# A change to a kernel

A Trainium2 kernel in raw Bass. Each change is traced through the code before it is run; then its result is given, and at the end why.

## The inputs

From the reference program:

~~~python
kernel_name = 'mk_xattn_seq_d1_seqx_r4_5ea32c'
_drawn_inputs = setup_inputs
def setup_inputs(seed: int=0):
    np.random.seed(seed)
    _w = jnp.asarray
    def _rec_inputs():
        import jax
        import jax.numpy as jnp
        _rk = jax.random.key(seed)
        x = -0.000125 + 0.9999 * jax.random.normal(jax.random.fold_in(_rk, 1), (32, 128, 1024), jnp.float32)
        _lenS = 128 - jax.random.randint(jax.random.fold_in(_rk, 7), (32,), 0, max(1, 128 // 4) + 1, jnp.int32)
        _lenS2 = 128 - jax.random.randint(jax.random.fold_in(_rk, 8), (32,), 0, max(1, 128 // 4) + 1, jnp.int32)
        _ctx_4096P = jax.random.normal(jax.random.fold_in(_rk, 11), (32, 16, 1024), jnp.float32)
        _ctx_4096c = jax.random.dirichlet(jax.random.fold_in(_rk, 511), 0.3 * jnp.ones((16,), jnp.float32), (32, 128))
        _ctx_4096t = jnp.einsum('bsk,bkd->bsd', _ctx_4096c, _ctx_4096P)
        _ctx_4096t = _ctx_4096t * jax.lax.rsqrt(jnp.mean(jnp.square(_ctx_4096t)) + 1e-12) * 0.953939
        ctx_4096 = -1.52775e-05 + 0.999936 * (_ctx_4096t + 0.3 * jax.random.normal(jax.random.fold_in(_rk, 611), (32, 128, 1024), jnp.float32))
        return (x, ctx_4096)
    x, ctx_4096 = _rec_inputs()
    def _L0_xattn_setup():
        import jax, jax.numpy as jnp
        import numpy as np
        NUM_HEADS = 8
        EPS = 1e-05
        def _conv1x1(W, b, t):
            return jnp.einsum('oc,bcl->bol', W, t) + b[None, :, None]
        key = jax.random.key(seed)
        ks = jax.random.split(key, 12)
        B, C, E, L = (16, 128, 128, 1024)
        s = lambda k, shape, sc=1.0: jax.random.normal(k, shape, dtype=jnp.float32) * sc
        return {'x': s(ks[0], (B, E, L)), 'y': s(ks[1], (B, C, L)), 'Wq': s(ks[2], (E, C), 0.02), 'bq': jnp.zeros((E,), jnp.float32), 'Wk': s(ks[3], (E, C), 0.02), 'bk': jnp.zeros((E,), jnp.float32), 'Wv': s(ks[4], (E, E), 0.02), 'bv': jnp.zeros((E,), jnp.float32), 'Wo': s(ks[5], (E, E), 0.02), 'bo': jnp.zeros((E,), jnp.float32), 'gn_w': jnp.ones((E,), jnp.float32), 'gn_b': jnp.zeros((E,), jnp.float32)}
    _L0_xattn_all = _L0_xattn_setup()
    _L0_xattn_in = {k: v for k, v in _L0_xattn_all.items() if k in ('Wq', 'bq', 'Wk', 'bk', 'Wv', 'bv', 'Wo', 'bo', 'gn_w', 'gn_b')}
    del _L0_xattn_all
    return {'x': x, 'ctx_4096': ctx_4096, 'L0_xattn_Wq': _L0_xattn_in['Wq'], 'L0_xattn_bq': _L0_xattn_in['bq'], 'L0_xattn_Wk': _L0_xattn_in['Wk'], 'L0_xattn_bk': _L0_xattn_in['bk'], 'L0_xattn_Wv': _L0_xattn_in['Wv'], 'L0_xattn_bv': _L0_xattn_in['bv'], 'L0_xattn_Wo': _L0_xattn_in['Wo'], 'L0_xattn_bo': _L0_xattn_in['bo'], 'L0_xattn_gn_w': _L0_xattn_in['gn_w'], 'L0_xattn_gn_b': _L0_xattn_in['gn_b']}
def setup_inputs(seed=0):
    import zlib
    import numpy as np
    out = dict(_drawn_inputs(seed))
    spreads = {'L0_xattn_bq': (0.0, 0.575),
     'L0_xattn_bk': (0.0, 0.575),
     'L0_xattn_bv': (0.0, 0.678),
     'L0_xattn_bo': (0.0, 0.1),
     'L0_xattn_gn_w': (1.0, 0.2),
     'L0_xattn_gn_b': (0.0, 0.1)}
    factors = {'ctx_4096': 4.089, 'L0_xattn_Wq': 2.903, 'L0_xattn_Wk': 2.724}
    for name, (base, spread) in spreads.items():
        noise = np.random.default_rng([zlib.crc32(name.encode()), seed]).standard_normal(out[name].shape)
        drawn = base * np.exp(spread * noise) if base else spread * noise
        out[name] = jnp.asarray(drawn.astype(out[name].dtype))
    for name, factor in factors.items():
        out[name] = (out[name] * factor).astype(out[name].dtype)
    return out
~~~

## The kernel

This version passes the check below.

~~~python
from contextlib import ExitStack
import concourse.bass as bass
from concourse import mybir
ALU = mybir.AluOpType
ACT = mybir.ActivationFunctionType
F32 = mybir.dt.float32
F32R = mybir.dt.float32r
HEADS = 8
EPS = 1e-5
OFF_HEAD = 1e30
SLOTS = 4
LAGS = 5
EARLY = 2
WARM_UP = 8
FILL = 1
def xattn_groupnorm_kernel(nc, x, yT, weights, biases, columns, out):
    B, E, L = x.shape
    C = yT.shape[2]
    P = 128
    assert E == P and C == P and L % (4 * P) == 0 and B % SLOTS == 0
    DH = E // HEADS
    CH = L // P
    HALF = L // 2
    HCH = CH // 2
    HL = 2 * C + 2
    SCALE = float(E) ** -0.5
    with ExitStack() as ctx:
        def sb(name, shape, dt=F32):
            return ctx.enter_context(nc.sbuf_tensor(name, shape, dt))
        def ps(name, shape, dt=F32):
            return ctx.enter_context(nc.psum_tensor(name, shape, dt))
        def sem(name):
            return ctx.enter_context(nc.semaphore(name))
        y_sb = sb("y_sb", [P, SLOTS, CH, C])
        x_sb = sb("x_sb", [P, SLOTS, L])
        out_sb = sb("out_sb", [P, SLOTS, L])
        hl_sb = sb("hl_sb", [P, SLOTS, CH, HL], F32R)
        lsuma = sb("lsuma", [P, CH // 4, C])
        lsumb = sb("lsumb", [P, CH // 4, C])
        lsum2 = sb("lsum2", [P, CH // 4, C])
        lsum = sb("lsum", [P, 2, C], F32R)
        b2_sb = sb("b2_sb", [P, 2, C], F32R)
        g_sb = sb("g_sb", [P, 2, C])
        s_sb = sb("s_sb", [P, 2])
        p_sb = sb("p_sb", [P, 2, E])
        sbk_sb = sb("sbk_sb", [P, 2, E])
        sc_sb = sb("sc_sb", [P, 2, E])
        a_sb = sb("a_sb", [P, 2, E])
        r_sb = sb("r_sb", [P, 2, E])
        m_sb = sb("m_sb", [P, 2, E + 1])
        smin = sb("smin", [P, 2])
        zsum = sb("zsum", [P, 2])
        zinv = sb("zinv", [P, 2])
        bn = sb("bn", [P, 2, 2, 6])
        mv = sb("mv", [P, 2, 2])
        colsum = sb("colsum", [P, 2])
        st_in = sb("st_in", [P, 2, 3])
        cp = sb("cp", [P, 2])
        nvar = sb("nvar", [P, 2])
        veps = sb("veps", [P, 2])
        rstd = sb("rstd", [P, 2])
        wshift = sb("wshift", [P, 2])
        gain = sb("gain", [P, 3])
        shift = sb("shift", [P, 3])
        w_in = sb("w_in", [P, 4, P])
        wkT, woT, wv = w_in[:, 1, :], w_in[:, 2, :], w_in[:, 3, :]
        wqT = sb("wqT", [P, P])
        ident = sb("ident", [P, P + 1])
        ident_r = sb("ident_r", [P, P], F32R)
        onesn = sb("onesn", [P, P])
        ones_r = sb("ones_r", [P, 2], F32R)
        mask = sb("mask", [P, HEADS, DH])
        diag = sb("diag", [P, 2, E])
        bqB = sb("bqB", [P, E])
        bkB = sb("bkB", [P, E])
        bq_col = sb("bq_col", [P, 1])
        k0 = sb("k0", [P, E])
        cols = sb("cols", [P, 6])
        bq_raw, bk_raw, bv, bo, gn_w, gn_b = cols[:, 0:1], cols[:, 1:2], cols[:, 2:3], cols[:, 3:4], cols[:, 4:5], cols[:, 5:6]
        nhalf = sb("nhalf", [P, 1])
        warm = sb("warm", [P, 1])
        g_ps = ps("g_ps", [P, 512])
        ps_ps = ps("ps_ps", [P, 4, P])
        rm_ps = ps("rm_ps", [P, 512])
        st_ps = ps("st_ps", [P, 512])
        o_ps = ps("o_ps", [P, 2, L])
        row_ps = rm_ps[:, 0:2 * E].rearrange("p (v e) -> p v e", v=2)
        p_ps, sc_ps, r_ps, m_ps = ps_ps[:, 0, :], ps_ps[:, 1, :], rm_ps[:, 0:P], rm_ps[:, 256:256 + E + 1]
        s_ps = g_ps[:, 2 * C:2 * C + 1]
        early_ps = st_ps[:, 4:4 + 2 * EARLY]
        o_last = [g_ps[:, :], ps_ps[:, :, :].rearrange("p a b -> p (a b)")]
        y_in = [sem(f"y_in{k}") for k in range(SLOTS)]
        x_in = [sem(f"x_in{k}") for k in range(SLOTS)]
        out_done = [sem(f"out_done{k}") for k in range(SLOTS)]
        w_loaded = sem("w_loaded")
        c_loaded = sem("c_loaded")
        const_pool = sem("const_pool")
        const_dve = sem("const_dve")
        rows_ready = sem("rows_ready")
        bq_copied = sem("bq_copied")
        bk_copied = sem("bk_copied")
        wq_scaled = sem("wq_scaled")
        k0_ready = sem("k0_ready")
        h_ready = sem("h_ready")
        l_ready = sem("l_ready")
        lsuma_ready = sem("lsuma_ready")
        lsumb_ready = sem("lsumb_ready")
        lsum2_ready = sem("lsum2_ready")
        lsum_ready = sem("lsum_ready")
        hl_ready = sem("hl_ready")
        b2_copied = sem("b2_copied")
        g_ready = sem("g_ready")
        g_copied = sem("g_copied")
        s_copied = sem("s_copied")
        p_ready = sem("p_ready")
        p_copied = sem("p_copied")
        sbk_ready = sem("sbk_ready")
        sc_ready = sem("sc_ready")
        smin_ready = sem("smin_ready")
        exp_done = sem("exp_done")
        zinv_ready = sem("zinv_ready")
        a_ready = sem("a_ready")
        r_ready = sem("r_ready")
        r_copied = sem("r_copied")
        m_ready = sem("m_ready")
        m_copied = sem("m_copied")
        o_ready = sem("o_ready")
        bn_done = sem("bn_done")
        mv_ready = sem("mv_ready")
        pivot_ready = sem("pivot_ready")
        dev_ready = sem("dev_ready")
        q_ready = sem("q_ready")
        st_ready = sem("st_ready")
        nvar_ready = sem("nvar_ready")
        veps_ready = sem("veps_ready")
        rstd_ready = sem("rstd_ready")
        wshift_ready = sem("wshift_ready")
        affine_ready = sem("affine_ready")
        affine_dve = sem("affine_dve")
        normed = sem("normed")
        normed_dve = sem("normed_dve")
        LAST = B - 1
        def live(b):
            return 0 <= b < B
        def loads(b):
            return 16 * (b // SLOTS + 1)
        def batch(dram, b):
            return dram[bass.ds(b, 1)].rearrange("a p l -> p (a l)")
        def half_of(half):
            return slice(half * HALF, (half + 1) * HALF)
        def o_half(b, half):
            return o_last[half] if b == LAST else o_ps[:, b % 2, half_of(half)]
        block = ctx.enter_context(nc.Block())
        @block.sync
        def _(sp):
            def load_y(b):
                if not live(b):
                    return
                if b >= SLOTS:
                    sp.wait_ge(l_ready, 2 * (b - SLOTS + 1))
                sp.dma_start(y_sb[:, b % SLOTS, :, :].rearrange("p j c -> p (j c)"),
                             yT[bass.ds(b, 1)].rearrange("a (p j) c -> p (a j c)", p=P)).then_inc(y_in[b % SLOTS], 16)
            def load_x(b):
                if not live(b):
                    return
                if b >= SLOTS:
                    sp.wait_ge(o_ready, 2 * (b - SLOTS + 1))
                sp.dma_start(x_sb[:, b % SLOTS, :], batch(x, b)).then_inc(x_in[b % SLOTS], 16)
            def store(b):
                if not live(b):
                    return
                if b == LAST:
                    sp.wait_ge(normed_dve, 1)
                    sp.dma_start(batch(out, b)[:, half_of(1)], out_sb[:, b % SLOTS, half_of(1)]).then_inc(out_done[b % SLOTS], 16)
                    return
                sp.wait_ge(normed, b + 1)
                sp.dma_start(batch(out, b), out_sb[:, b % SLOTS, :]).then_inc(out_done[b % SLOTS], 16)
            for b in range(SLOTS):
                load_y(b)
            for t in range(B + LAGS):
                if t >= 1:
                    load_y(t + SLOTS - 1)
                load_x(t)
                store(t - 5)
            for k in range(SLOTS):
                sp.wait_ge(out_done[k], 16 * (B // SLOTS + (k == LAST % SLOTS)))
        @block.gpsimd
        def _(pool):
            nc.gpsimd.memset(nhalf[:, :], -0.5).then_inc(const_pool, 1)
            nc.gpsimd.memset(ident[:, 0:P], 0.0).then_inc(const_pool, 1)
            nc.gpsimd.memset(mask[:, :, :], 0.0).then_inc(const_pool, 1)
            pool.wait_ge(const_pool, 3)
            nc.gpsimd.affine_select(out=ident[:, 0:P], in_=ident[:, 0:P], compare_op=ALU.not_equal, fill=1.0,
                                    base=0, pattern=[[-1, P]], channel_multiplier=1).then_inc(const_pool, 1)
            nc.gpsimd.affine_select(out=mask[:, :, :], in_=mask[:, :, :], compare_op=ALU.is_ge, fill=OFF_HEAD,
                                    base=0, pattern=[[-DH, HEADS], [0, DH]], channel_multiplier=1).then_inc(const_pool, 1)
            pool.wait_ge(const_pool, 5)
            nc.gpsimd.affine_select(out=mask[:, :, :], in_=mask[:, :, :], compare_op=ALU.is_ge, fill=OFF_HEAD,
                                    base=DH - 1, pattern=[[DH, HEADS], [0, DH]], channel_multiplier=-1).then_inc(const_pool, 1)
            def low(b, half):
                return hl_sb[:, b % SLOTS, half * HCH:(half + 1) * HCH, C:2 * C].bitcast(F32)
            def fold_first(b):
                if not EARLY <= b < B:
                    return
                n = b - EARLY
                pool.wait_ge(l_ready, 2 * b + 1)
                if n >= 1:
                    pool.wait_ge(lsum2_ready, n)
                part = low(b, 0)
                nc.gpsimd.tensor_tensor(lsuma[:, :, :], part[:, 0:HCH // 2, :], part[:, HCH // 2:HCH, :],
                                        ALU.add).then_inc(lsuma_ready, 1)
            def fold_second(b):
                if not EARLY <= b < B:
                    return
                n = b - EARLY
                pool.wait_ge(l_ready, 2 * b + 2)
                if n >= 1:
                    pool.wait_ge(lsum2_ready, n)
                part = low(b, 1)
                nc.gpsimd.tensor_tensor(lsumb[:, :, :], part[:, 0:HCH // 2, :], part[:, HCH // 2:HCH, :],
                                        ALU.add).then_inc(lsumb_ready, 1)
            def fold_sum(b):
                if not EARLY <= b < B:
                    return
                n = b - EARLY
                pool.wait_ge(lsuma_ready, n + 1)
                pool.wait_ge(lsumb_ready, n + 1)
                if n >= 1:
                    pool.wait_ge(lsum_ready, n)
                nc.gpsimd.tensor_tensor(lsum2[:, :, :], lsuma[:, :, :], lsumb[:, :, :], ALU.add).then_inc(lsum2_ready, 1)
            def fold_last(b):
                if not EARLY <= b < B:
                    return
                n = b - EARLY
                pool.wait_ge(lsum2_ready, n + 1)
                if n >= 2:
                    pool.wait_ge(g_ready, b - 1)
                nc.gpsimd.tensor_tensor(lsum[:, b % 2, :], lsum2[:, 0, :], lsum2[:, 1, :], ALU.add).then_inc(lsum_ready, 1)
            def inverse_deviation(b):
                if not live(b):
                    return
                pool.wait_ge(veps_ready, b + 1)
                if b >= 2:
                    pool.wait_ge(affine_ready, b - 1)
                nc.gpsimd.tensor_tensor(rstd[:, b % 2:b % 2 + 1], veps[:, b % 2:b % 2 + 1], nhalf[:, :], ALU.pow).then_inc(rstd_ready, 1)
            for t in range(B + LAGS):
                inverse_deviation(t - 5)
                fold_second(t - 1)
                fold_sum(t - 1)
                fold_last(t - 1)
                fold_first(t)
        @block.scalar
        def _(act):
            act.wait_ge(const_pool, 1)
            nc.scalar.activation(warm[:, :], nhalf[:, :], ACT.Exp)
            act.dma_start(cols[:, :], columns).then_inc(c_loaded, 16)
            act.dma_start(w_in[:, :, :].rearrange("p w c -> p (w c)"), weights).then_inc(w_loaded, 16)
            def round_half(b, half):
                if not live(b):
                    return
                if half == 0:
                    act.wait_ge(y_in[b % SLOTS], loads(b))
                    if b >= SLOTS:
                        act.wait_ge(g_ready, b - SLOTS + 1)
                chunks = slice(half * HCH, (half + 1) * HCH)
                nc.scalar.copy(hl_sb[:, b % SLOTS, chunks, 0:C], y_sb[:, b % SLOTS, chunks, :]).then_inc(h_ready, 1)
            def bias_rows():
                act.wait_ge(rows_ready, 1)
                nc.scalar.copy(bqB[:, :], row_ps[:, 0, :]).then_inc(bq_copied, 1)
                nc.scalar.copy(bkB[:, :], row_ps[:, 1, :]).then_inc(bk_copied, 1)
            def copy_cross(b):
                if not live(b):
                    return
                act.wait_ge(hl_ready, b + 1)
                if b >= 2:
                    act.wait_ge(g_copied, b - 1)
                nc.scalar.copy(b2_sb[:, b % 2, :], g_ps[:, C:2 * C]).then_inc(b2_copied, 1)
            def scale_bk(b):
                if not live(b):
                    return
                if b == 0:
                    act.wait_ge(bk_copied, 1)
                act.wait_ge(s_copied, b + 1)
                if b >= 2:
                    act.wait_ge(sc_ready, b - 1)
                nc.scalar.mul(sbk_sb[:, b % 2, :], bkB[:, :], s_sb[:, b % 2:b % 2 + 1]).then_inc(sbk_ready, 1)
            def exponential(b):
                if not live(b):
                    return
                act.wait_ge(smin_ready, b + 1)
                if b >= 2:
                    act.wait_ge(r_ready, b - 1)
                nc.scalar.activation(a_sb[:, b % 2, :], sc_sb[:, b % 2, :], ACT.Exp, bias=smin[:, b % 2:b % 2 + 1], scale=-1.0,
                                     accum_out=zsum[:, b % 2:b % 2 + 1]).then_inc(exp_done, 1)
            def normalise(b):
                if not live(b):
                    return
                act.wait_ge(zinv_ready, b + 1)
                nc.scalar.mul(a_sb[:, b % 2, :], a_sb[:, b % 2, :], zinv[:, b % 2:b % 2 + 1]).then_inc(a_ready, 1)
            def copy_r(b):
                if not live(b):
                    return
                act.wait_ge(r_ready, b + 1)
                if b >= 2:
                    act.wait_ge(m_ready, b - 1)
                nc.scalar.copy(r_sb[:, b % 2, :], r_ps).then_inc(r_copied, 1)
            def gain_and_shift(b):
                if not 0 <= b < LAST:
                    return
                if b == 0:
                    act.wait_ge(c_loaded, 16)
                act.wait_ge(rstd_ready, b + 1)
                nc.scalar.mul(gain[:, b % 2:b % 2 + 1], gn_w, rstd[:, b % 2:b % 2 + 1])
                act.wait_ge(wshift_ready, b + 1)
                nc.scalar.activation(shift[:, b % 2:b % 2 + 1], wshift[:, b % 2:b % 2 + 1], ACT.Identity,
                                     bias=gn_b, scale=rstd[:, b % 2:b % 2 + 1]).then_inc(affine_ready, 1)
            def output(b):
                if not live(b):
                    return
                if b >= SLOTS:
                    act.wait_ge(out_done[b % SLOTS], loads(b - SLOTS))
                if b == LAST:
                    act.wait_ge(affine_dve, 1)
                    nc.scalar.activation(out_sb[:, b % SLOTS, half_of(0)], o_half(b, 0), ACT.Identity,
                                         bias=shift[:, 2:3], scale=gain[:, 2:3]).then_inc(normed, 1)
                    act.wait_ge(normed, B)
                    act.dma_start(batch(out, b)[:, half_of(0)], out_sb[:, b % SLOTS, half_of(0)]).then_inc(out_done[b % SLOTS], 16)
                    return
                act.wait_ge(affine_ready, b + 1)
                nc.scalar.activation(out_sb[:, b % SLOTS, :], o_ps[:, b % 2, :], ACT.Identity,
                                     bias=shift[:, b % 2:b % 2 + 1], scale=gain[:, b % 2:b % 2 + 1]).then_inc(normed, 1)
            for t in range(B + LAGS):
                exponential(t - 3)
                normalise(t - 3)
                gain_and_shift(t - 5)
                scale_bk(t - 2)
                copy_r(t - 3)
                round_half(t, 0)
                output(t - 5)
                if t == 0:
                    round_half(0, 1)
                    bias_rows()
                if t == 1:
                    round_half(1, 1)
                copy_cross(t - 1)
                if t > 1:
                    round_half(t, 1)
        @block.vector
        def _(dve):
            nc.vector.memset(onesn[:, :], -1.0 / E).then_inc(const_dve, 1)
            nc.vector.memset(ones_r[:, :].bitcast(F32), 1.0).then_inc(const_dve, 1)
            nc.vector.memset(hl_sb[:, :, :, 2 * C:HL].bitcast(F32), 1.0).then_inc(const_dve, 1)
            dve.wait_ge(const_pool, 6)
            nc.vector.tensor_copy(ident_r[:, :], ident[:, 0:P]).then_inc(const_dve, 1)
            dve.wait_ge(c_loaded, 16)
            nc.vector.tensor_scalar(diag[:, 0, :], ident[:, 0:P], bq_raw, SCALE * E, ALU.mult, ALU.mult).then_inc(const_dve, 1)
            nc.vector.tensor_scalar(diag[:, 1, :], ident[:, 0:P], bk_raw, -float(E), ALU.mult, ALU.mult).then_inc(const_dve, 1)
            nc.vector.tensor_scalar(bq_col[:, :], bq_raw, -SCALE * L, None, ALU.mult).then_inc(const_dve, 1)
            def rest_half(b, half):
                if not live(b):
                    return
                chunks = slice(half * HCH, (half + 1) * HCH)
                dve.wait_ge(h_ready, 2 * b + 1 + half)
                nc.vector.tensor_tensor(hl_sb[:, b % SLOTS, chunks, C:2 * C], y_sb[:, b % SLOTS, chunks, :],
                                        hl_sb[:, b % SLOTS, chunks, 0:C].bitcast(F32), ALU.subtract).then_inc(l_ready, 1)
            def scale_wq():
                dve.wait_ge(w_loaded, 16)
                nc.vector.tensor_scalar(wqT[:, :], w_in[:, 0, :], -SCALE, None, ALU.mult).then_inc(wq_scaled, 1)
            def mask_and_bias():
                dve.wait_ge(bk_copied, 1)
                dve.wait_ge(const_dve, 7)
                nc.vector.scalar_tensor_tensor(out=k0[:, :], in0=bkB[:, :], scalar=bq_col[:, :],
                                               in1=mask[:, :, :].rearrange("p h d -> p (h d)"),
                                               op0=ALU.mult, op1=ALU.add).then_inc(k0_ready, 1)
            def add_gram(b):
                if not live(b):
                    return
                dve.wait_ge(g_ready, b + 1)
                if b >= 2:
                    dve.wait_ge(p_ready, b - 1)
                nc.vector.tensor_tensor(g_sb[:, b % 2, :], g_ps[:, 0:C], b2_sb[:, b % 2, :].bitcast(F32), ALU.add).then_inc(g_copied, 1)
            def copy_sum(b):
                if not live(b):
                    return
                dve.wait_ge(g_ready, b + 1)
                if b >= 2:
                    dve.wait_ge(sbk_ready, b - 1)
                if b < EARLY:
                    nc.vector.tensor_scalar(s_sb[:, b % 2:b % 2 + 1], s_ps, early_ps[:, 2 * b:2 * b + 1], None, ALU.add).then_inc(s_copied, 1)
                else:
                    nc.vector.tensor_copy(s_sb[:, b % 2:b % 2 + 1], s_ps).then_inc(s_copied, 1)
            def add_query_bias(b):
                if not live(b):
                    return
                if b == 0:
                    dve.wait_ge(bq_copied, 1)
                dve.wait_ge(s_copied, b + 1)
                dve.wait_ge(p_ready, b + 1)
                if b >= 2:
                    dve.wait_ge(sc_ready, b - 1)
                nc.vector.scalar_tensor_tensor(out=p_sb[:, b % 2, :], in0=bqB[:, :], scalar=s_sb[:, b % 2:b % 2 + 1],
                                               in1=p_ps, op0=ALU.mult, op1=ALU.add).then_inc(p_copied, 1)
            def minimum(b):
                if not live(b):
                    return
                if b == 0:
                    dve.wait_ge(k0_ready, 1)
                if b >= 2:
                    dve.wait_ge(exp_done, b - 1)
                dve.wait_ge(sc_ready, b + 1)
                nc.vector.tensor_tensor_reduce(out=sc_sb[:, b % 2, :], in0=sc_ps, in1=k0[:, :], scale=1.0,
                                               scalar=3e38, op0=ALU.add, op1=ALU.min,
                                               accum_out=smin[:, b % 2:b % 2 + 1]).then_inc(smin_ready, 1)
            def invert_sum(b):
                if not live(b):
                    return
                dve.wait_ge(exp_done, b + 1)
                nc.vector.reciprocal(zinv[:, b % 2:b % 2 + 1], zsum[:, b % 2:b % 2 + 1]).then_inc(zinv_ready, 1)
            def fold_matrix(b):
                if not live(b):
                    return
                dve.wait_ge(m_ready, b + 1)
                nc.vector.tensor_tensor_reduce(out=m_sb[:, b % 2, 0:E], in0=m_ps[:, 0:E], in1=ident[:, 0:P], scale=1.0,
                                               scalar=0.0, op0=ALU.add, op1=ALU.add, accum_out=colsum[:, b % 2:b % 2 + 1])
                nc.vector.tensor_tensor(m_sb[:, b % 2, E:E + 1], m_ps[:, E:E + 1], bo, ALU.add).then_inc(m_copied, 1)
            def pivot_column(b):
                if not live(b):
                    return
                dve.wait_ge(x_in[b % SLOTS], loads(b))
                dve.wait_ge(m_copied, b + 1)
                nc.vector.scalar_tensor_tensor(out=st_in[:, (b + 1) % 2, 2:3], in0=colsum[:, b % 2:b % 2 + 1],
                                               scalar=x_sb[:, b % SLOTS, 0:1], in1=m_sb[:, b % 2, E:E + 1],
                                               op0=ALU.mult, op1=ALU.add).then_inc(pivot_ready, 1)
            def statistics_of(b, half):
                if not live(b):
                    return
                dve.wait_ge(o_ready, 2 * b + 1 + half)
                nc.vector.bn_stats(bn[:, b % 2, half, :], o_half(b, half)).then_inc(bn_done, 1)
            def aggregate(b):
                if not live(b):
                    return
                dve.wait_ge(bn_done, 2 * b + 2)
                nc.vector.bn_aggr(mv[:, b % 2, :], bn[:, b % 2, :, :].rearrange("p a b -> p (a b)")).then_inc(mv_ready, 1)
            def deviation(b):
                if not live(b):
                    return
                dve.wait_ge(mv_ready, b + 1)
                nc.vector.tensor_tensor(st_in[:, b % 2, 0:1], mv[:, b % 2, 0:1], cp[:, b % 2:b % 2 + 1], ALU.add).then_inc(dev_ready, 1)
            def square(b):
                if not live(b):
                    return
                dve.wait_ge(dev_ready, b + 1)
                nc.vector.tensor_scalar(st_in[:, b % 2, 1:2], st_in[:, b % 2, 0:1], st_in[:, b % 2, 0:1], mv[:, b % 2, 1:2],
                                        ALU.mult, ALU.add).then_inc(q_ready, 1)
            def negative_variance(b):
                if not live(b):
                    return
                dve.wait_ge(st_ready, b + 2)
                nc.vector.tensor_scalar(nvar[:, b % 2:b % 2 + 1], st_ps[:, 0:1], st_ps[:, 0:1], st_ps[:, 1:2],
                                        ALU.mult, ALU.add).then_inc(nvar_ready, 1)
            def shift_by_pivot(b):
                if not live(b):
                    return
                dve.wait_ge(st_ready, b + 1)
                nc.vector.tensor_tensor(cp[:, b % 2:b % 2 + 1], m_sb[:, b % 2, E:E + 1], st_ps[:, 2:3], ALU.add)
            def weighted_shift(b):
                if not live(b):
                    return
                if b >= 2:
                    dve.wait_ge(affine_ready, b - 1)
                dve.wait_ge(st_ready, b + 2)
                nc.vector.scalar_tensor_tensor(out=wshift[:, b % 2:b % 2 + 1], in0=st_ps[:, 0:1], scalar=cp[:, b % 2:b % 2 + 1],
                                               in1=gn_w, op0=ALU.add, op1=ALU.mult).then_inc(wshift_ready, 1)
            def variance(b):
                if not live(b):
                    return
                dve.wait_ge(nvar_ready, b + 1)
                nc.vector.tensor_scalar(veps[:, b % 2:b % 2 + 1], nvar[:, b % 2:b % 2 + 1], -1.0, EPS,
                                        ALU.mult, ALU.add).then_inc(veps_ready, 1)
            def last_output():
                h = LAST % 2
                dve.wait_ge(rstd_ready, B)
                nc.vector.tensor_tensor(gain[:, 2:3], gn_w, rstd[:, h:h + 1], ALU.mult)
                dve.wait_ge(wshift_ready, B)
                nc.vector.scalar_tensor_tensor(out=shift[:, 2:3], in0=wshift[:, h:h + 1], scalar=rstd[:, h:h + 1],
                                               in1=gn_b, op0=ALU.mult, op1=ALU.add).then_inc(affine_dve, 1)
                dve.wait_ge(out_done[LAST % SLOTS], loads(LAST - SLOTS))
                dve.wait_ge(affine_dve, 1)
                nc.vector.tensor_scalar(out_sb[:, LAST % SLOTS, half_of(1)], o_half(LAST, 1), gain[:, 2:3],
                                        shift[:, 2:3], ALU.mult, ALU.add).then_inc(normed_dve, 1)
            for t in range(B + LAGS):
                copy_sum(t - 2)
                rest_half(t - 1, 1)
                statistics_of(t - 4, 0)
                statistics_of(t - 4, 1)
                add_query_bias(t - 2)
                aggregate(t - 4)
                deviation(t - 4)
                fold_matrix(t - 3)
                square(t - 4)
                pivot_column(t - 3)
                rest_half(t, 0)
                if t == 1:
                    scale_wq()
                if t == 2:
                    mask_and_bias()
                minimum(t - 2)
                negative_variance(t - 4)
                shift_by_pivot(t - 3)
                weighted_shift(t - 4)
                variance(t - 4)
                add_gram(t - 1)
                invert_sum(t - 2)
            last_output()
        @block.tensor
        def _(pe):
            def product(dst, lhsT, rhs, start=True, stop=True, **more):
                return nc.tensor.matmul(dst, lhsT, rhs, start=start, stop=stop, **more)
            def keep_busy(count):
                for _ in range(count):
                    product(o_ps[:, 1, 0:P], onesn[:, :], onesn[:, :])
            def gram(b, half):
                if not live(b):
                    return
                pe.wait_ge(l_ready, 2 * b + 1 + half)
                if half == 0 and b >= 1:
                    pe.wait_ge(g_copied, b)
                    pe.wait_ge(s_copied, b)
                for c in range(half * HCH, (half + 1) * HCH):
                    mm = product(g_ps[:, 0:HL], hl_sb[:, b % SLOTS, c, 0:C], hl_sb[:, b % SLOTS, c, :],
                                 start=(c == 0), stop=(c == CH - 1))
                if half == 1:
                    mm.then_inc(hl_ready, 1)
            def transpose_cross(b):
                if not live(b):
                    return
                pe.wait_ge(b2_copied, b + 1)
                transposed = product(g_ps[:, 0:C], b2_sb[:, b % 2, :], ident_r[:, :], start=False, skip_group_check=True)
                if b < EARLY:
                    for c in range(CH):
                        low = product(early_ps[:, 2 * b:2 * b + 2], hl_sb[:, b, c, C:2 * C], ones_r[:, :],
                                      start=(c == 0), stop=(c == CH - 1))
                    low.then_inc(g_ready, 1)
                else:
                    pe.wait_ge(lsum_ready, b - EARLY + 1)
                    product(g_ps[:, 2 * C:HL], lsum[:, b % 2, :], ones_r[:, :], start=False,
                            skip_group_check=True).then_inc(g_ready, 1)
            def query(b):
                if not live(b):
                    return
                if b == 0:
                    pe.wait_ge(wq_scaled, 1)
                pe.wait_ge(g_copied, b + 1)
                if b >= 1:
                    pe.wait_ge(smin_ready, b)
                product(p_ps, g_sb[:, b % 2, :], wqT[:, :]).then_inc(p_ready, 1)
            def scores(b):
                if not live(b):
                    return
                pe.wait_ge(p_copied, b + 1)
                pe.wait_ge(sbk_ready, b + 1)
                product(sc_ps, p_sb[:, b % 2, :], wkT, stop=False)
                product(sc_ps, wqT[:, :], sbk_sb[:, b % 2, :], start=False).then_inc(sc_ready, 1)
            def softmax_product(b):
                if not live(b):
                    return
                pe.wait_ge(a_ready, b + 1)
                if b >= 1:
                    pe.wait_ge(m_copied, b)
                product(r_ps, a_sb[:, b % 2, :], woT).then_inc(r_ready, 1)
            def value_product(b):
                if not live(b):
                    return
                pe.wait_ge(r_copied, b + 1)
                product(m_ps[:, 0:E], wv, r_sb[:, b % 2, :])
                product(m_ps[:, E:E + 1], r_sb[:, b % 2, :], bv).then_inc(m_ready, 1)
            def input_product(b, half):
                if not live(b):
                    return
                if half == 0:
                    pe.wait_ge(m_copied, b + 1)
                    pe.wait_ge(x_in[b % SLOTS], loads(b))
                    if 2 <= b < LAST:
                        pe.wait_ge(normed, b - 1)
                product(o_half(b, half), m_sb[:, b % 2, 0:E], x_sb[:, b % SLOTS, half_of(half)]).then_inc(o_ready, 1)
            def statistics(b):
                if live(b):
                    pe.wait_ge(q_ready, b + 1)
                if live(b + 1):
                    pe.wait_ge(pivot_ready, b + 2)
                if live(b) or live(b + 1):
                    part = slice(0 if live(b) else 2, 3 if live(b + 1) else 2)
                    product(st_ps[:, part], onesn[:, :], st_in[:, b % 2, part]).then_inc(st_ready, 1)
            pe.wait_ge(const_dve, 1)
            keep_busy(WARM_UP)
            pe.wait_ge(const_dve, 6)
            product(row_ps[:, :, :].rearrange("p v e -> p (v e)"), onesn[:, :],
                    diag[:, :, :].rearrange("p v e -> p (v e)")).then_inc(rows_ready, 1)
            for t in range(B + LAGS):
                input_product(t - 4, 0)
                input_product(t - 4, 1)
                softmax_product(t - 3)
                query(t - 2)
                gram(t - 1, 0)
                value_product(t - 3)
                gram(t - 1, 1)
                scores(t - 2)
                statistics(t - 4)
                transpose_cross(t - 1)
                if t == 1 or t == 2:
                    keep_busy(FILL)
_INS = ['x', 'ctx', 'weights', 'biases', 'columns']
_OUTS = [((32, 128, 1024), 'float32')]
def kernel(x, ctx_4096, L0_xattn_Wq, L0_xattn_bq, L0_xattn_Wk, L0_xattn_bk, L0_xattn_Wv, L0_xattn_bv,
           L0_xattn_Wo, L0_xattn_bo, L0_xattn_gn_w, L0_xattn_gn_b):
    import numpy as _np
    import concourse.bacc as _bacc
    from concourse import mybir as _mybir
    from concourse.bass_utils import run_bass_kernel_spmd as _run
    Wq, Wk, Wv, Wo = (_np.asarray(w) for w in (L0_xattn_Wq, L0_xattn_Wk, L0_xattn_Wv, L0_xattn_Wo))
    laid_out = {
        "x": _np.asarray(x),
        "ctx": _np.swapaxes(_np.asarray(ctx_4096), 1, 2),
        "weights": _np.concatenate([Wq.T, Wk.T, Wo.T, Wv], axis=1),
        "biases": _np.stack([_np.asarray(v) for v in (L0_xattn_bq, L0_xattn_bk)]),
        "columns": _np.stack([_np.asarray(v) for v in (L0_xattn_bq, L0_xattn_bk, L0_xattn_bv, L0_xattn_bo,
                                                       L0_xattn_gn_w, L0_xattn_gn_b)], axis=1),
    }
    nc = _bacc.Bacc("TRN2", target_bir_lowering=False, num_devices=1)
    arrays, args = {}, []
    for name in _INS:
        a = _np.ascontiguousarray(laid_out[name])
        arrays[f"in_{name}_dram"] = a
        args.append(nc.dram_tensor(f"in_{name}_dram", a.shape, _mybir.dt.from_np(a.dtype), kind="ExternalInput").ap())
    for i, (shape, dtype) in enumerate(_OUTS):
        dt = _mybir.dt.from_np(_np.dtype(dtype))
        args.append(nc.dram_tensor(f"out_{i}_dram", shape, dt, kind="ExternalOutput").ap())
    xattn_groupnorm_kernel(nc, *args)
    r = _run(nc, [arrays], core_ids=[0])
    got = tuple(r.results[0][f"out_{i}_dram"] for i in range(len(_OUTS)))
    return got[0]
~~~

## The check

Each version is built for the chip and then run in the instruction-level simulator with its race detector on. The run must end, and the outputs must be finite and agree with the reference within bounds. A version can fail by a data race, a semaphore race, a deadlock, NaN or inf, wrong values, a read of memory that it has not written, or a refusal by the build. The simulator fills memory that was never written with NaN and refuses most reads of bytes that still belong to an earlier tile.

## Change 1, to the kernel above

~~~diff
--- before.py
+++ after.py
@@ -51,7 +51,7 @@
         smin = sb("smin", [P, 2])
         zsum = sb("zsum", [P, 2])
         zinv = sb("zinv", [P, 2])
-        bn = sb("bn", [P, 2, 2, 6])
+        bn = sb("bn", [P, 2, 4, 6])
         mv = sb("mv", [P, 2, 2])
         colsum = sb("colsum", [P, 2])
         st_in = sb("st_in", [P, 2, 3])
@@ -329,7 +329,7 @@
                 act.wait_ge(affine_ready, b + 1)
                 nc.scalar.activation(out_sb[:, b % SLOTS, :], o_ps[:, b % 2, :], ACT.Identity,
                                      bias=shift[:, b % 2:b % 2 + 1], scale=gain[:, b % 2:b % 2 + 1]).then_inc(normed, 1)
-            for t in range(B + LAGS):
+            for t in range(B):
                 exponential(t - 3)
                 normalise(t - 3)
                 gain_and_shift(t - 5)
@@ -345,6 +345,28 @@
                 copy_cross(t - 1)
                 if t > 1:
                     round_half(t, 1)
+            b = LAST
+            exponential(b - 2)
+            normalise(b - 2)
+            scale_bk(b - 1)
+            gain_and_shift(b - 4)
+            copy_r(b - 2)
+            output(b - 4)
+            exponential(b - 1)
+            copy_cross(b)
+            normalise(b - 1)
+            scale_bk(b)
+            copy_r(b - 1)
+            gain_and_shift(b - 3)
+            output(b - 3)
+            exponential(b)
+            normalise(b)
+            copy_r(b)
+            gain_and_shift(b - 2)
+            output(b - 2)
+            gain_and_shift(b - 1)
+            output(b - 1)
+            output(b)
         @block.vector
         def _(dve):
             nc.vector.memset(onesn[:, :], -1.0 / E).then_inc(const_dve, 1)
@@ -434,13 +456,19 @@
             def statistics_of(b, half):
                 if not live(b):
                     return
+                if b == LAST:
+                    for q in (2 * half, 2 * half + 1):
+                        dve.wait_ge(o_ready, 2 * b + 1 + q)
+                        nc.vector.bn_stats(bn[:, b % 2, q, :], o_half(b, half)[:, q % 2 * HALF // 2:(q % 2 + 1) * HALF // 2]).then_inc(bn_done, 1)
+                    return
                 dve.wait_ge(o_ready, 2 * b + 1 + half)
                 nc.vector.bn_stats(bn[:, b % 2, half, :], o_half(b, half)).then_inc(bn_done, 1)
             def aggregate(b):
                 if not live(b):
                     return
-                dve.wait_ge(bn_done, 2 * b + 2)
-                nc.vector.bn_aggr(mv[:, b % 2, :], bn[:, b % 2, :, :].rearrange("p a b -> p (a b)")).then_inc(mv_ready, 1)
+                parts = 4 if b == LAST else 2
+                dve.wait_ge(bn_done, 2 * b + parts)
+                nc.vector.bn_aggr(mv[:, b % 2, :], bn[:, b % 2, 0:parts, :].rearrange("p a b -> p (a b)")).then_inc(mv_ready, 1)
             def deviation(b):
                 if not live(b):
                     return
@@ -474,6 +502,8 @@
             def variance(b):
                 if not live(b):
                     return
+                if b >= 2:
+                    dve.wait_ge(rstd_ready, b - 1)
                 dve.wait_ge(nvar_ready, b + 1)
                 nc.vector.tensor_scalar(veps[:, b % 2:b % 2 + 1], nvar[:, b % 2:b % 2 + 1], -1.0, EPS,
                                         ALU.mult, ALU.add).then_inc(veps_ready, 1)
@@ -488,7 +518,7 @@
                 dve.wait_ge(affine_dve, 1)
                 nc.vector.tensor_scalar(out_sb[:, LAST % SLOTS, half_of(1)], o_half(LAST, 1), gain[:, 2:3],
                                         shift[:, 2:3], ALU.mult, ALU.add).then_inc(normed_dve, 1)
-            for t in range(B + LAGS):
+            for t in range(B):
                 copy_sum(t - 2)
                 rest_half(t - 1, 1)
                 statistics_of(t - 4, 0)
@@ -511,6 +541,58 @@
                 variance(t - 4)
                 add_gram(t - 1)
                 invert_sum(t - 2)
+            b = LAST
+            copy_sum(b - 1)
+            statistics_of(b - 3, 0)
+            rest_half(b, 1)
+            add_query_bias(b - 1)
+            statistics_of(b - 3, 1)
+            aggregate(b - 3)
+            fold_matrix(b - 2)
+            minimum(b - 1)
+            deviation(b - 3)
+            pivot_column(b - 2)
+            square(b - 3)
+            invert_sum(b - 1)
+            negative_variance(b - 3)
+            variance(b - 3)
+            copy_sum(b)
+            weighted_shift(b - 3)
+            add_gram(b)
+            statistics_of(b - 2, 0)
+            add_query_bias(b)
+            fold_matrix(b - 1)
+            statistics_of(b - 2, 1)
+            minimum(b)
+            shift_by_pivot(b - 2)
+            pivot_column(b - 1)
+            invert_sum(b)
+            aggregate(b - 2)
+            statistics_of(b - 1, 0)
+            deviation(b - 2)
+            square(b - 2)
+            statistics_of(b - 1, 1)
+            negative_variance(b - 2)
+            variance(b - 2)
+            fold_matrix(b)
+            aggregate(b - 1)
+            shift_by_pivot(b - 1)
+            pivot_column(b)
+            deviation(b - 1)
+            weighted_shift(b - 2)
+            square(b - 1)
+            statistics_of(b, 0)
+            negative_variance(b - 1)
+            shift_by_pivot(b)
+            weighted_shift(b - 1)
+            variance(b - 1)
+            statistics_of(b, 1)
+            aggregate(b)
+            deviation(b)
+            square(b)
+            negative_variance(b)
+            variance(b)
+            weighted_shift(b)
             last_output()
         @block.tensor
         def _(pe):
@@ -582,6 +664,11 @@
                     pe.wait_ge(x_in[b % SLOTS], loads(b))
                     if 2 <= b < LAST:
                         pe.wait_ge(normed, b - 1)
+                if b == LAST:
+                    for q in (0, HALF // 2):
+                        product(o_half(b, half)[:, q:q + HALF // 2], m_sb[:, b % 2, 0:E],
+                                x_sb[:, b % SLOTS, half * HALF + q:half * HALF + q + HALF // 2]).then_inc(o_ready, 1)
+                    return
                 product(o_half(b, half), m_sb[:, b % 2, 0:E], x_sb[:, b % SLOTS, half_of(half)]).then_inc(o_ready, 1)
             def statistics(b):
                 if live(b):
@@ -596,7 +683,7 @@
             pe.wait_ge(const_dve, 6)
             product(row_ps[:, :, :].rearrange("p v e -> p (v e)"), onesn[:, :],
                     diag[:, :, :].rearrange("p v e -> p (v e)")).then_inc(rows_ready, 1)
-            for t in range(B + LAGS):
+            for t in range(B):
                 input_product(t - 4, 0)
                 input_product(t - 4, 1)
                 softmax_product(t - 3)
@@ -609,6 +696,32 @@
                 transpose_cross(t - 1)
                 if t == 1 or t == 2:
                     keep_busy(FILL)
+            b = LAST
+            input_product(b - 3, 0)
+            query(b - 1)
+            input_product(b - 3, 1)
+            softmax_product(b - 2)
+            gram(b, 0)
+            value_product(b - 2)
+            scores(b - 1)
+            gram(b, 1)
+            input_product(b - 2, 0)
+            statistics(b - 3)
+            transpose_cross(b)
+            softmax_product(b - 1)
+            input_product(b - 2, 1)
+            query(b)
+            value_product(b - 1)
+            scores(b)
+            input_product(b - 1, 0)
+            input_product(b - 1, 1)
+            softmax_product(b)
+            statistics(b - 2)
+            value_product(b)
+            input_product(b, 0)
+            statistics(b - 1)
+            input_product(b, 1)
+            statistics(b)
 _INS = ['x', 'ctx', 'weights', 'biases', 'columns']
 _OUTS = [((32, 128, 1024), 'float32')]
 def kernel(x, ctx_4096, L0_xattn_Wq, L0_xattn_bq, L0_xattn_Wk, L0_xattn_bk, L0_xattn_Wv, L0_xattn_bv,
~~~

### Trace

1. The diff, in order.
 - `bn` grows to `[P, 2, 4, 6]`, which is 48 more bytes per partition.
 - The scalar loop stops at t = B-1 = 31, and a written-out tail follows with its own order.
 - `statistics_of` and `aggregate`: batch 31 gets four quarters (`o_ready`, `bn_done`, PSUM `g_ps` and `ps_ps`).
 - `variance` gains a wait on `rstd_ready`.
 - The vector loop stops at 31, with a reordered tail touching `cp`, `st_in`, `mv`, `bn`.
 - `input_product`: batch 31 issues two 256-column products per half, each incrementing `o_ready`.
 - The tensor loop stops at 31, with a reordered tail.

2. Is any stage lost or doubled? With B = 32, the scalar loop reaches exponential 28, gain_and_shift 26, scale_bk 29, copy_r 28, output 26, copy_cross 30. The tail adds 29-31, 27-30, 30-31, 29-31, 27-31, 31. Vector: statistics_of, aggregate, deviation, square, negative_variance, weighted_shift, variance reach 27 and the tail adds 28-31. fold_matrix, pivot_column, shift_by_pivot reach 28 and get 29-31. copy_sum, minimum, add_query_bias, invert_sum get 30-31, and add_gram and the second rest_half get 31. Tensor: input_product and statistics get 28-31, softmax and value 29-31, query and scores 30-31, gram and transpose_cross 31. Nothing is missing.

3. Counts for batch 31. Earlier batches leave `o_ready` at 62, and the four products bring it to 66. The waits `2 * b + 1 + q` ask for 63, 64, 65, 66. `bn_done` reaches 62 + 4 = 66, equal to `2 * b + parts`. Slices `q % 2 * HALF // 2` give 0:256 and 256:512. `load_x`'s wait on `o_ready` stops at batch 27, so the larger count upsets nothing. The four groups of 256 are equal. Counts close.

4. Does the tail deadlock? The vector tail's `minimum(30)` needs `scores(30)`, behind `value_product(29)`, which needs `copy_r(29)`; that follows `gain_and_shift(27)`, needing `rstd_ready` 28 and so `variance(27)`, done in the loop. `transpose_cross(31)` needs `lsum_ready` 30; the pool reaches that fold after `inverse_deviation(27)`, also free. `statistics(28)` needs `square(28)` and `pivot_column(29)`, both ahead of `negative_variance(28)`. `exponential(31)` follows `output(28)`, which needs `weighted_shift(28)` and `variance(28)`, both earlier than `minimum(31)`. `softmax_product(31)` sits ahead of `statistics(29)` and needs `invert_sum(31)`, which precedes `negative_variance(29)`. `statistics(30)` needs `square(30)` and `pivot_column(31)`, both ahead of `negative_variance(30)`. No cycle.

5. The new `dve.wait_ge(rstd_ready, b - 1)` in `variance`: for b = 31 it wants 30, given by `inverse_deviation(29)`. That needs `veps_ready` 30 and `affine_ready` 28, from `variance(29)` and `gain_and_shift(27)`. It protects `veps[:, b % 2]` and does not block.

6. `st_ps` overwrites. `statistics(29)` waits `q_ready` 30. The readers of `statistics(28)` are `negative_variance(28)`, `weighted_shift(28)`, `shift_by_pivot(29)`, all ahead of `square(29)` on the vector queue. `statistics(30)` waits for `square(30)`; `weighted_shift(29)` and `shift_by_pivot(30)` come before it. `statistics(31)` waits for `square(31)`, after `shift_by_pivot(31)` and `weighted_shift(30)`. Closed.

7. Who orders `cp` from write to read? `shift_by_pivot` writes `cp[:, b % 2:b % 2 + 1]` with no increment; `deviation` reads it after `dve.wait_ge(mv_ready, b + 1)`. In the old loop, `shift_by_pivot(b)` came at t = b+3 and `aggregate(b)` at t = b+4, so the `mv_ready` increment came from an instruction behind the write.
 - Batch 29: `shift_by_pivot(b - 2)`, later `aggregate(b - 2)`, then `deviation(b - 2)`. Covered.
 - Batch 31: `shift_by_pivot(b)`, later `aggregate(b)`, then `deviation(b)`. Covered.
 - Batch 30: `aggregate(b - 1)`, `shift_by_pivot(b - 1)`, `pivot_column(b)`, `deviation(b - 1)`. Here `mv_ready` 31 is incremented by an instruction ahead of the write.

8. Does anything else between cover batch 30? `pivot_column(31)` waits on `x_in` and on `m_copied` 32, which `fold_matrix(31)` raised before the write. `deviation(30)` waits only on `mv_ready` 31. So the read of `cp[:, 0:1]` has no semaphore behind its write. The Trainium skill's VectorE page says DRAIN does not make a same-engine read-after-write safe; it also reports that one intervening vector op removed the stale read on silicon, and `pivot_column(31)` is one. That bears on values, not on a recorded ordering: no wait orders this pair, so a race detector can report it.

9. The quarter products and banks. For b = 31, half 0, `o_half` is `g_ps[:, :]`, 512 fp32, one 2 KiB bank. The tensor queue issues the product into columns 0:256, then with no wait the product into 256:512. `statistics_of(31, 0)` with q = 0 waits for `o_ready` 63, raised by the first product, and reads `g_ps[:, 0:256]`. Nothing makes the second product wait for that read, nor that read wait for 64.

10. Are disjoint columns enough? The Trainium skill's PSUM page says two engines on one bank × quadrant collide even at different addresses, with wrong data and an error. All 128 partitions are used by both, so every quadrant is shared. The second product directly follows the first, and the reader is released at the first's completion, so overlap is likely. Half 1 repeats it in `ps_ps`: the read waits for 65 while the product giving 66 runs. The old code read a half only after its single product had filled the bank.

11. Other bank sharing in the tail. `input_product(31, 0)` into `g_ps` waits `m_copied` 32, behind `add_gram(31)` and `copy_sum(31)`; `ps_ps` was last read by `minimum(31)`, also earlier. `softmax_product(31)` waits `m_copied` 31 before writing `rm_ps`. These close.

12. `m_sb` reuse: `fold_matrix(31)` needs `m_ready` 32 from `value_product(31)`, queued behind `input_product(29, 1)`. `st_in`: `deviation(30)` follows `negative_variance(28)`, which waited for `statistics(28)`. `bn[:, 1]` for batch 31 is rewritten after `deviation(29)` waited for `aggregate(29)`. Closed.

13. Weighing. Counts, coverage and progress hold. Two orderings are missing: the tensor write of a bank's second quarter against the vector read of its first (`o_ready` 63 and 65), and `cp` for batch 30. The unordered `cp` pair comes earlier in program order; the bank pair is unordered in both halves. Both are data races, so a race report is expected before any value comparison.

Verdict before the run: it fails with a data race (chance of passing: 7 in 100).

### Result

The version failed with a data race.

~~~text
RaceCondition: Single-core race (core 0)
READ(cp) without proper synchronization with prior op WRITE(cp) which is DVE instruction #665, but this READ is only synchronized with DVE instructions through #664.
Prior Instruction I-2935 : DVE TensorTensor wait:S[st_ready]>=31 out=[dt.float32@cp_set:[[2, 128], [1, 1]]] in=[dt.float32@m_sb_set+128:[[258, 128], [1, 1]], dt.float32@st_ps_set+2:[[512, 128], [1, 1]]] op=AluOpType.add 
Current Instruction I-2940 : DVE TensorTensor wait:S[mv_ready]>=31 out=[dt.float32@st_in_set:[[6, 128], [1, 1]]] in=[dt.float32@mv_set:[[4, 128], [1, 1]], dt.float32@cp_set:[[2, 128], [1, 1]]] op=AluOpType.add  update:S[dev_ready]++1
~~~

## Trying a fix

Steps 7 and 8 found this: I-2935, #665, is `shift_by_pivot(30)`, writing `cp`; I-2940 is `deviation(30)`, covered only through #664, `aggregate(30)`. Putting the write before that increment restores the order. Steps 9 and 10's bank overlap in batch 31 is mended too.

~~~diff
--- before.py
+++ after.py
@@ -459,5 +459,5 @@
                 if b == LAST:
                     for q in (2 * half, 2 * half + 1):
-                        dve.wait_ge(o_ready, 2 * b + 1 + q)
+                        dve.wait_ge(o_ready, 2 * b + 2 + 2 * half)
                         nc.vector.bn_stats(bn[:, b % 2, q, :], o_half(b, half)[:, q % 2 * HALF // 2:(q % 2 + 1) * HALF // 2]).then_inc(bn_done, 1)
                     return
@@ -576,6 +576,6 @@
             variance(b - 2)
             fold_matrix(b)
+            shift_by_pivot(b - 1)
             aggregate(b - 1)
-            shift_by_pivot(b - 1)
             pivot_column(b)
             deviation(b - 1)
~~~

`mv_ready` 31 now comes from behind the `cp` write, as for batches 29 and 31. The moved `st_ready` 31 wait cannot block: `fold_matrix(31)` already needed `value_product(31)`, queued after `statistics(29)`. Quarter statistics wait for 64 and 66 of 66 increments, so each bank is fully written first. The reordered tails may still hide another unordered pair, but the remaining buffer reuses are covered by waits. Chance of passing: 87 in 100.

The patched version passed the check.

The run confirms that raising `mv_ready` behind the `cp` write satisfies the check. It does not test the `o_ready` hunk alone, and the patched version was not run on a chip. That hunk cures the bank overlap by the rule, but gives up reading the first quarter while the second is computed. Putting the two quarters of a half in separate banks would keep that overlap; `rm_ps`, free by then, could serve one half, and the other half would need a further free bank.

## Why change 1 failed

With no explicit drain or barrier between them, a read on the vector queue is ordered after a write only where a wait at or before the read counts the write's own increment or one that is ordered after the write; the detector applies this within one queue too. The old loop had that: `shift_by_pivot(b)` at t = b+3, `aggregate(b)` at t = b+4.

On a chip, the VectorE page reports the stale read gone with one intervening op, here `pivot_column(31)`, so this pair is likely only the checker's objection; not run.

The trace in hindsight. Steps 7 and 8 decided it, naming batch 30, `cp[:, 0:1]` and `mv_ready` 31. One figure in step 1 is false: `bn` grows from 24 to 48 fp32 elements per partition, which is 96 more bytes, not 48. Nothing later rests on it.

The runs do not show whether the check would report the overlap of steps 9 and 10: a product writing a bank while `bn_stats` reads its other quarter. The first run stopped at `cp`, and the patched version no longer has the overlap. By the PSUM page's bank × quadrant rule it gives an error and can give wrong data on a chip where the two coincide; not run.

To carry over. When a software-pipelined loop's tail is written out in a new order, list each write that raises no semaphore and check that a wait at or before its reader still counts an increment ordered after that write, from a later instruction on its queue or through a chain of waits. When a PSUM tile is split for earlier reads, check whether a write to one piece can run beside another engine's read of a piece in the same bank and quadrant.
